# A change to a kernel

A Trainium2 kernel in raw Bass. Each change is traced through the code before it is run; then its result is given, and at the end why.

## The inputs

From the reference program:

~~~python
kernel_name = 'mk_vit_tower_d4_tok_img256_r4_57e772'
~~~

The reference program's inputs, by name, type and shape:

~~~text
x: float32 [128, 64, 64, 3]
L0_tok_input_grid: float32 [64, 64, 2]
L0_tok_P_w: float32 [5, 32]
L0_tok_P_b: float32 [32]
L0_tok_spec_wr: float32 [4, 32, 32, 16, 16]
L0_tok_spec_wi: float32 [4, 32, 32, 16, 16]
L0_tok_conv_w: float32 [4, 32, 32, 3, 3]
L0_tok_conv_b: float32 [4, 32]
L0_tok_Q1_w: float32 [32, 32]
L0_tok_Q1_b: float32 [32]
L0_tok_Q2_w: float32 [32, 1]
L0_tok_Q2_b: float32 [1]
L0_attn_Wq: float32 [64, 64]
L0_attn_bq: float32 [64]
L0_attn_Wk: float32 [64, 64]
L0_attn_bk: float32 [64]
L0_attn_Wv: float32 [64, 64]
L0_attn_bv: float32 [64]
L0_attn_Wl: float32 [64, 64]
L0_attn_bl: float32 [64]
L0_attn_gamma: float32 [64]
L0_attn_beta: float32 [64]
L0_ffn_ln1_w: float32 [64]
L0_ffn_ln2_w: float32 [64]
L0_ffn_wq: float32 [64, 64]
L0_ffn_wk: float32 [32, 64]
L0_ffn_wv: float32 [32, 64]
L0_ffn_wo: float32 [64, 64]
L0_ffn_router_w: float32 [8, 64]
L0_ffn_w1: float32 [8, 170, 64]
L0_ffn_w2: float32 [8, 64, 170]
L0_ffn_w3: float32 [8, 170, 64]
L1_attn_ln1_g: float32 [64]
L1_attn_ln1_b: float32 [64]
L1_attn_qkv_w: float32 [64, 192]
L1_attn_qkv_b: float32 [192]
L1_attn_bias_table: float32 [1023]
L1_attn_scale: float32 []
L1_attn_proj_w: float32 [64, 64]
L1_attn_proj_b: float32 [64]
L1_attn_ln2_g: float32 [64]
L1_attn_ln2_b: float32 [64]
L1_ffn_W1: float32 [64, 256]
L1_ffn_b1: float32 [256]
L1_ffn_Wg: float32 [256, 8]
L1_ffn_bg: float32 [8]
L1_ffn_Wd: float32 [8, 256, 64]
L1_ffn_bd: float32 [8, 64]
L2_attn_ln1_g: float32 [64]
L2_attn_ln1_b: float32 [64]
L2_attn_Wx: float32 [64, 256]
L2_attn_bx: float32 [256]
L2_attn_Wq: float32 [32, 4]
L2_attn_Wk: float32 [32, 4]
L2_attn_Wv: float32 [32, 32]
L2_attn_Wo: float32 [256, 64]
L2_attn_bo: float32 [64]
L2_attn_ln2_g: float32 [64]
L2_attn_ln2_b: float32 [64]
L2_attn_W1: float32 [64, 256]
L2_attn_b1: float32 [256]
L2_attn_W2: float32 [256, 64]
L2_attn_b2: float32 [64]
L2_ffn_sW1: float32 [64, 64]
L2_ffn_sb1: float32 [64]
L2_ffn_sW2: float32 [64, 128]
L2_ffn_sb2: float32 [128]
L2_ffn_sW3: float32 [128, 64]
L2_ffn_sb3: float32 [64]
L2_ffn_eW1: float32 [4, 64, 128]
L2_ffn_eb1: float32 [4, 128]
L2_ffn_eW2: float32 [4, 128, 64]
L2_ffn_eb2: float32 [4, 64]
L2_ffn_eW3: float32 [4, 64, 64]
L2_ffn_eb3: float32 [4, 64]
L2_ffn_gW: float32 [64, 4]
L2_ffn_gb: float32 [4]
L3_attn_Wq: float32 [64, 512]
L3_attn_Wk: float32 [64, 512]
L3_attn_Wv: float32 [64, 512]
L3_attn_Wo: float32 [512, 64]
L3_ffn_Wg: float32 [64, 8]
L3_ffn_bg: float32 [8]
L3_ffn_W1: float32 [8, 64, 128]
L3_ffn_b1: float32 [8, 128]
L3_ffn_W2: float32 [8, 128, 64]
L3_ffn_b2: float32 [8, 64]
~~~

## The kernel

This version passes the check below. Parts that the changes do not touch are left out, as marked.

~~~python
import numpy as np
import concourse.bass as bass
from concourse import mybir
from contextlib import ExitStack
F32 = mybir.dt.float32
ACT = mybir.ActivationFunctionType
ALU = mybir.AluOpType
AX = mybir.AxisListType
IMGS, ROWS, COLS, WID, LAYERS = 128, 64, 64, 32, 4
MX, MY = 16, 16
J = ROWS // 2
PIX = J * COLS
MODES = 2 * MX * MY
CH = 512
NCH = PIX // CH
PAIRS = IMGS // 2
KXT = 4
XT = IMGS * 6 // 128
ET = 1 + XT
# ... lines 20 to 25 stand in the diff
    a = np.arange(8)
    cls = [(px, py) for px in range(2) for py in range(2)]
    j, w = np.arange(16).reshape(4, 4), np.arange(32)
    fwd = np.zeros((4, 4, 32, 4, 2, 8, 8))
    inv = np.zeros((4, 8, 8, 2, 16, 32))
    for k, (px, py) in enumerate(cls):
        kx, ky = 2 * a + px, 2 * a + py
# ... lines 33 to 37 left out
    fwd = fwd.transpose(1, 2, 0, 3, 4, 5, 6).reshape(128, 4, 4, 128)
    inv = inv.reshape(4, 128, CH).transpose(1, 0, 2)
    kx = EVEN_FIRST
# ... lines 41 to 53 left out
def build_tokenizer(nc, x_pairs, grid_rows, embed_w, embed_b, spec_uv, conv_w, conv_b, q1_w, q1_b, q2_w, q2_b,
                    fwd_dram, inv_dram, tw_dram, eye_dram, tok, h_dram, g_dram, m_dram):
    with ExitStack() as ctx:
        sb = lambda n, s: ctx.enter_context(nc.sbuf_tensor(n, s, F32))
        pb = lambda n: ctx.enter_context(nc.psum_tensor(n, [128, CH], F32))
        sem = lambda n: ctx.enter_context(nc.semaphore(n))
        arena = sb("arena", [128, 2 * 8192])
# ... lines 61 to 69 stand in the diff
        eye = sb("eye", [128, 128])
        mode_tile = [sb(f"mode_tile{u}", [128, MX // KXT, 2, 64]) for u in range(2)]
        work = sb("work", [128, 9216])
        x_modes = work[:, 0:8192].rearrange("p (n m) -> p n m", m=MX * MY)
# ... lines 74 to 81 left out
        expand_bd = sb("expand_bd", [128, 128])
# ... lines 83 to 91 left out
        uv = [sb(f"uv{u}", [128, 2, MY, WID]) for u in range(2)]
        twid = [sb(f"twid{u}", [128, 8]) for u in range(2)]
# ... lines 94 to 102 left out
        mbank = [zbank[0], zbank[1], tbank[0], tbank[1]]
        xbank = [gbank[0], gbank[1], abank[0], abank[1]]
# ... lines 105 to 110 stand in the diff
        zeroed = sem("tiles_zeroed")
        zeroed_v = sem("borders_zeroed")
# ... lines 113 to 121 stand in the diff
        x_rows_in = [sem(f"x_rows_loaded{u}") for u in range(2)]
        expanded = sem("modes_expanded")
        expand_act = sem("expanded_copied_act")
        expand_dve = sem("expanded_copied_dve")
        x_conv_done = sem("x_conv_done")
        x_conv_ready = sem("x_conv_ready")
        rows_loaded = [sem(f"rows_loaded{u}") for u in range(2)]
        modes_loaded = [sem(f"modes_loaded{u}") for u in range(2)]
        z_done = sem("z_done")
# ... lines 131 to 135 left out
        h_new = sem("h_new")
# ... lines 137 to 139 left out
        cols_folded = sem("cols_folded")
        fwd_done = sem("fwd_done")
        g_ready = sem("g_ready")
        h_stored = [sem(f"h_stored{u}") for u in range(2)]
        g_stored = [sem(f"g_stored{u}") for u in range(2)]
# ... lines 145 to 150 left out
        quarter_in = [sem(f"quarter_loaded{u}") for u in range(2)]
        uv_in = [sem(f"uv_loaded{u}") for u in range(2)]
        part_ready = sem("partial_ready")
        mixw_ready = sem("mix_weights_ready")
        mix_done = sem("mix_done")
        mixed_act = sem("mixed_copied_act")
# ... lines 157 to 163 stand in the diff
                body(i)
        def over_layer(eng, body):
            body(0)
            with eng.Fori(1, NP - 1) as i:
                body(i)
            body(NP - 1)
        def over_head(eng, body):
            body(0)
            body(1)
# ... lines 173 to 178 stand in the diff
            return isinstance(n, int) and n == PAIRS - 1
# ... lines 180 to 215 stand in the diff
            sp.wait_ge(zeroed, NZERO)
            if t == 0:
# ... lines 218 to 223 stand in the diff
                nonlocal n
                sp.dma_start(dst, src).then_inc(consts, 16)
                n += 1
            load(inv[:], inv_dram)
            bias = lambda ap: ap.rearrange("(c o) -> c o", o=1)
            row = lambda ap: ap.rearrange("(o c) -> o c", o=1)
            for g in range(4):
# ... lines 231 to 242 stand in the diff
                    load(embed_t[part, at + 12 + k:at + 13 + k], bias(embed_w[k, :]))
                load(embed_t[part, at + 14:at + 15], bias(embed_b))
            for k in range(4):
                part = slice(32 * k, 32 * k + 32)
                load(q1_bias[part, :], bias(q1_b))
                load(q1_bd[part, part], q1_w)
                load(q2_bd[part, k:k + 1], q2_w)
# ... lines 250 to 298 stand in the diff
                    sp.dma_start(conv_bd[32 * (so + dy):32 * (so + dy) + 32, :, 32 * so:32 * so + 32],
                                 conv_w[bass.ds(l, 1), dy, :, :, :].rearrange("l c x o -> (l c) x o"))\
                        .then_inc(conv_in, 16)
            for k in range(4):
                sp.dma_start(conv_bias[32 * k:32 * k + 32, :],
                             conv_b[bass.ds(l, 1), :].rearrange("l (c o) -> (l c) o", o=1)).then_inc(conv_in, 16)
        NCONV = 10
        def sp_store_rows(sp, u, n, before):
            sp.wait_ge(h_new, NCH * (before + n + 1))
            sp.wait_ge(zeroed, NZERO)
            sp.dma_start(h_dram[bass.ds(n, 1), :, :, :, :].rearrange("a g s c n -> (a g s c) n"),
                         rows_out[u]).then_inc(h_stored[u], 16)
        def sp_store_modes(sp, u, n, before):
            sp.wait_ge(g_ready, before + n + 1)
            sp.wait_ge(zeroed, NZERO)
            sp.dma_start(g_dram[:, :, :, :, bass.ds(2 * n, 2), :].rearrange("s c r q a m -> a (s c) (r q) m"),
                         modes_out[u][:].rearrange("p (k m) -> p k m", k=8)).then_inc(g_stored[u], 16)
        def sp_store_tokens(sp, u, n):
            sp.wait_ge(tok_ready, n + 1)
            sp.wait_ge(zeroed, NZERO)
# ... lines 319 to 322 left out
        def sp_stores(sp, u, n, l):
            if warm(n):
                sp_store_modes(sp, u, n - 2, ET + PAIRS * l)
            if not is_first(n):
                sp_store_rows(sp, 1 - u, n - 1, PAIRS * l)
        def sp_last_stores(sp, l):
# ... lines 329 to 344 stand in the diff
                                 m_dram[bass.ds(n, 1), a, :, :].rearrange("x (t p) c -> p (x t) c", p=128))\
                        .then_inc(modes_loaded[u], 16)
            load_modes_of(0, 0)
            def body(i):
                for u in range(2):
                    n = 2 * i + u
                    if warm(n):
# ... lines 352 to 368 stand in the diff
                            sp.wait_ge(zeroed, NZERO)
                        load_modes_of(1 - u, n + 1)
                    if not last:
                        sp_stores(sp, u, n, l)
                    elif warm(n):
                        sp_store_tokens(sp, u, n - 2)
            over_layer(sp, body)
# ... lines 376 to 384 stand in the diff
                sp.wait_ge(mixed_dve, 32 * l + 2 * (kx + 1))
                sp.wait_ge(zeroed, NZERO)
                px, a = kx // 8, kx % 8
# ... lines 388 to 442 stand in the diff
                layer(l, "mid")
            layer(LAYERS - 1, "last")
            for u in range(2):
                sp.wait_ge(tok_stored[u], 64 * NP)
                sp.wait_ge(h_stored[u], 16 * NP * (LAYERS - 1))
                sp.wait_ge(g_stored[u], 16 * NP * (LAYERS - 1))
                sp.wait_ge(m_stored[u], 16 * 8 * LAYERS)
# ... lines 450 to 458 stand in the diff
            nc.gpsimd.memset(q1_bd[:], 0.0).then_inc(zeroed, 1)
            nc.gpsimd.memset(q2_bd[:], 0.0).then_inc(zeroed, 1)
            nc.gpsimd.memset(conv_bd[:], 0.0).then_inc(zeroed, 1)
        def before_layers(kind, l):
            return ET + PAIRS * l, PAIRS * l
        def pe_inverse(pe, u, i, l, k):
            n = 2 * i + u + PAIRS * l
            if k == 0:
                pe.wait_ge(modes_loaded[u], 32 * (i + NP * l + 1))
# ... lines 468 to 473 left out
        def pe_z(pe, u, i, kind, l, o):
            n = 2 * i + u
            before, layers = before_layers(kind, l)
            c, bank = ORDER[o], zbank[o % 2]
            cols = slice(CH * c, CH * c + CH)
            k = NCH * (n + layers) + o
            if not (isinstance(n, int) and NCH * n + o < 2):
# ... lines 481 to 487 stand in the diff
                                            rows[:, :, 0:COLS], start=True, stop=True)
                last.then_inc(z_done, 1)
                return
            if o == 0:
                pe.wait_ge(rows_loaded[u], 48 * (i + NP * (l - 1) + 1))
            grid = lambda ap: ap.rearrange("p (j w) -> p j w", w=COLS)
            out = [grid(bank[64 * a:64 * a + 64, :]) for a in range(2)]
            src = [grid(rows_in[u][:, a, cols]) for a in range(2)]
            for a in range(2):
                nc.tensor.matmul(out[a], conv_bd[:, 1, :], src[a], start=True, stop=False)
            for a in range(2):
                nc.tensor.matmul(out[a][:, :, 1:COLS], conv_bd[:, 0, :], src[a][:, :, 0:COLS - 1], start=False, stop=False)
            for a in range(2):
                last = nc.tensor.matmul(out[a][:, :, 0:COLS - 1], conv_bd[:, 2, :], src[a][:, :, 1:COLS],
                                        start=False, stop=True)
            last.then_inc(z_done, 1)
# ... lines 504 to 526 left out
        def pe_pair(pe, u, i, kind, l):
            n = 2 * i + u
            before, _ = before_layers(kind, l)
            first = isinstance(n, int) and n == 0
            fold = kind != "last"
            late = fold and not first
            following = not is_last(n)
# ... lines 534 to 547 stand in the diff
                next_inverse(1)
                pe_z(pe, u, i, kind, l, 3)
                pe_head(pe, u, n, 3)
                return
# ... lines 552 to 558 stand in the diff
            if late:
                pe_forward(pe, 1 - u, n - 1, before, 1)
            next_inverse(1)
            pe_z(pe, u, i, kind, l, 3)
# ... lines 563 to 567 left out
        def pe_head(pe, u, n, o):
            first = first_step(n, o)
            if first is not None:
# ... lines 571 to 575 left out
                rows = rows_out[u if o >= 2 else 1 - u]
# ... lines 577 to 597 left out
        def _(pe):
            def run(kind, l):
                def body(i):
                    for u in range(2):
# ... lines 602 to 638 stand in the diff
                            pe.wait_ge(mixed_act if y % 2 == 0 else mixed_dve, 32 * l + 2 * kx - 1 + y // 2)
                        for yy in range(4):
# ... lines 641 to 645 left out
                        last.then_inc(mix_done, 1)
# ... lines 647 to 650 left out
            pe.wait_ge(basis_in, 32)
# ... lines 652 to 660 left out
            for dx in range(3):
                last = nc.tensor.matmul(abank[0][32 * dx:32 * dx + 32, 0:64], embed_t[:], conv_bd[:, dx, :],
# ... lines 663 to 669 stand in the diff
                mix_out(l)
# ... lines 671 to 675 left out
        def _(act):
# ... lines 677 to 703 left out
            def pair(u, n, kind, l, i):
# ... lines 705 to 726 left out
            def run(kind, l):
# ... lines 728 to 731 left out
                if kind != "last":
                    turned_copy(PAIRS - 1 + before_layers(kind, l)[0], 1)
# ... lines 734 to 756 stand in the diff
                        for k, (so, r) in enumerate([(0, 0), (0, 1), (1, 0), (1, 1)]):
                            g = 4 * kx + k
                            if g >= 2:
                                act.wait_ge(mixw_ready, 64 * l + g - 1)
# ... lines 761 to 763 left out
                    if kx >= 1:
                        m = kx - 1
                        for y in (0, 2):
                            act.wait_ge(mix_done, 64 * l + 4 * m + y + 1)
                            if m >= 2:
# ... lines 769 to 774 stand in the diff
                if kind == "first":
                    act.wait_ge(x_conv_done, 1)
                    nc.scalar.activation(x_conv[0:96, :], abank[0][0:96, 0:64], ACT.Identity).then_inc(x_conv_ready, 1)
# ... lines 778 to 787 left out
        def _(dve):
# ... lines 789 to 806 left out
            def new_rows(u, n, kind, l, o):
                before, layers = before_layers(kind, l)
                g = n + before
                if o == 0 and (kind != "first" or warm(n)):
# ... lines 811 to 813 left out
                    elif warm(n):
                        dve.wait_ge(q1_done, NCH * (n - 1))
# ... lines 816 to 819 left out
                dve.wait_ge(z_done, k + 1)
# ... lines 821 to 824 left out
                nc.vector.scalar_tensor_tensor(out=out, in0=out, scalar=0.01, in1=out, op0=ALU.mult, op1=ALU.max)\
                    .then_inc(h_new, 1)
            def fold(u, g, q, h):
# ... lines 828 to 834 stand in the diff
                    up, low = (rows_out[u][:, CH * c:CH * c + CH] for c in (ORDER[2 * q], ORDER[2 * q + 1]))
                    out = [by_row[:, x, :] for x in range(2)]
                if not (isinstance(g, int) and g == 0 and q == 0):
                    dve.wait_ge(cols_folded, 2 * g + q)
                nc.vector.tensor_tensor(out[0], up, low, ALU.add)
                nc.vector.tensor_tensor(out[1], up, low, ALU.subtract).then_inc(rows_folded, 1)
# ... lines 841 to 862 left out
            def pair(u, n, kind, l, i):
# ... lines 864 to 922 left out
            def run(kind, l):
# ... lines 924 to 928 left out
                if kind == "last":
                    for o in range(NCH):
                        head(0, PAIRS, o, NP)
# ... lines 932 to 953 stand in the diff
                            dve.wait_ge(mix_done, 64 * l + 4 * (kx - 1))
                        dve.wait_ge(uv_in[v], 48 * (8 * l + kx // 2 + 1))
                        for k, (so, r) in enumerate([(0, 0), (0, 1), (1, 0), (1, 1)]):
                            dve.wait_ge(part_ready, 64 * l + 4 * kx + k + 1)
                            nc.vector.scalar_tensor_tensor(out=mix_w[v][:, :, r, so, :], in0=uv[v][:, 1 - r, :, :],
                                                           scalar=twid[v][:, 4 * so + 2 * r + 1:4 * so + 2 * r + 2],
                                                           in1=partial[k % 2][:], op0=ALU.mult, op1=ALU.add)\
                                .then_inc(mixw_ready, 1)
                    if kx >= 1:
                        m = kx - 1
                        for y in (1, 3):
                            dve.wait_ge(mix_done, 64 * l + 4 * m + y + 1)
# ... lines 966 to 978 stand in the diff
                if t >= 1:
# ... lines 980 to 982 left out
            dve.wait_ge(consts, 16 * NCONSTS)
# ... lines 984 to 1015 left out
    c["before"] = np.tile((e[None, :] < e[:, None]).astype(np.float32).reshape(1, 64), (128, 1))
# ... lines 1017 to 1026 left out
def block_weights(i):
    w = {}
    col = lambda v: np.asarray(v).reshape(-1, 1)
    row = lambda v: np.broadcast_to(np.asarray(v).reshape(1, -1), (128, np.asarray(v).size))
# ... lines 1031 to 1118 left out
def packed(parts):
    total = sum(np.asarray(v).shape[1] for v in parts.values())
    out, at, where = np.zeros((128, total), np.float32), 0, {}
# ... lines 1122 to 1195 left out
    def sem(self, stage, who):
        return self.sems[stage, who]
# ... lines 1198 to 1201 left out
    def __init__(self, signals, who, eng, stage, it, apart=False):
        self.s, self.who, self.eng, self.stage, self.it, self.apart = signals, who, eng, stage, it, apart
# ... lines 1204 to 1211 left out
def build_blocks(nc, tok, out_dram, weights_dram, consts_dram, where_w, where_c):
    with ExitStack() as ctx:
        sb = lambda n, s: ctx.enter_context(nc.sbuf_tensor(n, s, F32))
        sem = lambda n: ctx.enter_context(nc.semaphore(n))
        wts = sb("weights", [128, weights_dram.shape[1]])
        cst = sb("constants", [128, consts_dram.shape[1]])
        def W(name):
            src, where = (wts, where_w) if name in where_w else (cst, where_c)
            p, at, n = where[name]
# ... lines 1221 to 1235 left out
        banks = [ctx.enter_context(nc.psum_tensor(f"banks{u}", [128, 4, 512], F32)) for u in R]
# ... lines 1237 to 1243 left out
        eye = W("eye")
# ... lines 1245 to 1257 left out
        def moments_vector(d, tag, src, first=None):
# ... lines 1259 to 1281 left out
        def ln_vector(d, tag, src, dst, first=None):
# ... lines 1283 to 1315 left out
        def flip_tensor(p, tag, src, after, bank=0):
# ... lines 1317 to 1332 left out
        at = lambda t: 128 * (2 * (t % 2) + t // 2)
# ... lines 1334 to 1515 left out
        def l0f_tensor(p):
# ... lines 1517 to 1533 left out
            for u in R:
                p.need("act", "v", u)
                p.need("dve", "k", u)
                for b in range(BATCHES):
                    o = slice(64 * (b % 2), 64 * (b % 2) + 64)
                    for g in range(4):
                        rows = slice(32 * g, 32 * g + 16)
# ... lines 1541 to 1584 left out
            for j in range(NTILE + 1):
                if j < NTILE:
                    cols = slice(128 * j, 128 * j + 128)
# ... lines 1588 to 1718 left out
        def small_softmax(d, src, n, after, exp_step, at=96, who="pe", by_half=lambda ap: ap):
# ... lines 1720 to 1738 left out
        def small_exp(a, n, step, at=96):
# ... lines 1740 to 1784 left out
        def weigh_vector(d, t, bank, weight, n, after, bias=None):
# ... lines 1786 to 2376 left out
    scratch = lambda name, shape: nc.dram_tensor(name, shape, F32, kind="Internal").ap()
# ... lines 2378 to 2387 left out
~~~

## The check

Each version is built for the chip and then run in the instruction-level simulator with its race detector on. The run must end, and the outputs must be finite and agree with the reference within bounds. A version can fail by a data race, a semaphore race, a deadlock, NaN or inf, wrong values, a read of memory that it has not written, or a refusal by the build. The simulator fills memory that was never written with NaN and refuses most reads of bytes that still belong to an earlier tile.

## Change 1, to the kernel above

~~~diff
--- before.py
+++ after.py
@@ -20,6 +20,7 @@
 PITCH = COLS + 1
 PLANE = (J + 2) * PITCH + 1
 SPAN = (J - 1) * PITCH + COLS
+RUN = J * PITCH + 1
 ORDER = (0, 2, 1, 3)
 EVEN_FIRST = np.concatenate([np.arange(0, 16, 2), np.arange(1, 16, 2)])
 def tokenizer_constants():
@@ -61,9 +62,9 @@
         modes_q = [arena[:, 8192 * u:8192 * u + 8192].rearrange("p (n m) -> p n m", n=IMGS) for u in range(2)]
         rows_in = [arena[:, 4096 * u:4096 * u + 4096].rearrange("p (a n) -> p a n", a=2) for u in range(2)]
         rows_out = [arena[:, 8448 + 2048 * u:8448 + 2048 * u + 2048] for u in range(2)]
-        planes = [arena[:, 2304 * u:2304 * u + PLANE] for u in range(2)]
-        inner = [arena[:, 2304 * u + PITCH + 1:2304 * u + PITCH + 1 + J * PITCH]
-                 .rearrange("p (j w) -> p j w", w=PITCH)[:, :, 0:COLS] for u in range(2)]
+        planes = [arena[:, 2304 * t:2304 * t + PLANE] for t in range(ET)]
+        inner = [arena[:, 2304 * t + PITCH + 1:2304 * t + PITCH + 1 + J * PITCH]
+                 .rearrange("p (j w) -> p j w", w=PITCH)[:, :, 0:COLS] for t in range(ET)]
         x_rows = [arena[:, 4160 * u:4160 * u + 4160].rearrange("p (a n) -> p a n", a=2) for u in range(2)]
         fwd = sb("fwd_basis", [128, 4, 4, 128])
         inv = sb("inv_basis", [128, 4, CH])
@@ -105,6 +106,8 @@
         scratch = lambda name, shape: nc.dram_tensor(name, shape, F32, kind="Internal").ap()
         x_pad = scratch("x_pad", (PAIRS, 2, 2, 3, PLANE))
         grid_pad = scratch("grid_pad", (2, 3, PLANE))
+        x_slots = scratch("x_slots", (IMGS, 4, 3, RUN))
+        grid_slots = scratch("grid_slots", (4, 3, RUN))
         x_spec = scratch("x_spec", (IMGS, 6, 2, MX * MY))
         grid_spec = scratch("grid_spec", (6, 2, MX * MY))
         consts = sem("consts_loaded")
@@ -113,9 +116,9 @@
         conv_in = sem("conv_weights_loaded")
         q_ready = sem("q_bias_scaled")
         basis_in = sem("basis_loaded")
-        x_in = [sem(f"x_loaded{u}") for u in range(2)]
-        grid_in = sem("grid_loaded")
-        pad_stored = [sem(f"planes_stored{u}") for u in range(2)]
+        tile_in = [sem(f"tile_loaded{t}") for t in range(ET)]
+        pad_stored = sem("planes_stored")
+        slots_stored = sem("slots_stored")
         x_stored = [sem(f"x_modes_stored{u}") for u in range(2)]
         x_modes_in = sem("x_modes_loaded")
         grid_rows_in = sem("grid_rows_loaded")
@@ -157,7 +160,7 @@
         mixed_dve = sem("mixed_copied_dve")
         m_stored = [sem(f"m_stored{u}") for u in range(2)]
         NP = PAIRS // 2
-        NZERO = 9
+        NZERO = 6 + ET + 1
         def over_pairs(eng, body):
             body(0)
             with eng.Fori(1, NP) as i:
@@ -173,6 +176,8 @@
             with eng.Fori(2, NP - 1) as i:
                 body(i)
             body(NP - 1)
+        def expand_banks(q, i):
+            return xbank if q >= 2 or i % 2 == 0 else mbank
         def is_first(n):
             return isinstance(n, int) and n == 0
         def is_last(n):
@@ -180,36 +185,8 @@
         def warm(n):
             return not (isinstance(n, int) and n < 2)
         x_flat = x_pairs.rearrange("n p x -> (n p) x")
-        pad_flat = x_pad.rearrange("n a s c x -> (n a s c) x")
         spec_flat = x_spec.rearrange("g p r m -> (g p) (r m)")
         tile_buffer = lambda t: (t + 1) % 2
-        def sp_load_tile(sp, t):
-            u = tile_buffer(t)
-            if t == 0:
-                for s in range(2):
-                    sp.dma_start(inner[u][3 * s:3 * s + 2, :, :],
-                                 grid_rows[2 * s:2 * s + 2, :].rearrange("p (j w) -> p j w", w=COLS)).then_inc(grid_in, 16)
-                return
-            if t >= 2:
-                sp.wait_ge(pad_stored[u], 16 * (t // 2))
-                sp.wait_ge(zeroed, NZERO)
-                sp.wait_ge(cols_folded, 2 * (t - 1))
-                sp.wait_ge(zeroed, NZERO)
-            sp.dma_start(inner[u], x_flat[128 * (t - 1):128 * t, :].rearrange("p (j w) -> p j w", w=COLS))\
-                .then_inc(x_in[u], 16)
-        def tile_loaded(eng, t):
-            if t == 0:
-                eng.wait_ge(grid_in, 32)
-            else:
-                eng.wait_ge(x_in[tile_buffer(t)], 16 * ((t + 1) // 2) if t % 2 else 16 * (t // 2))
-        def sp_store_plane(sp, t):
-            u = tile_buffer(t)
-            tile_loaded(sp, t)
-            sp.wait_ge(zeroed, NZERO)
-            if t == 0:
-                sp.dma_start(grid_pad.rearrange("s k x -> (s k) x"), planes[u][0:6, :]).then_inc(pad_stored[u], 16)
-            else:
-                sp.dma_start(pad_flat[128 * (t - 1):128 * t, :], planes[u]).then_inc(pad_stored[u], 16)
         def sp_store_spectrum(sp, t):
             u = tile_buffer(t)
             sp.wait_ge(g_ready, t + 1)
@@ -218,6 +195,36 @@
                 sp.dma_start(grid_spec.rearrange("p r m -> p (r m)"), modes_out[u][0:6, :]).then_inc(x_stored[u], 16)
             else:
                 sp.dma_start(spec_flat[128 * (t - 1):128 * t, :], modes_out[u][:]).then_inc(x_stored[u], 16)
+        pad_flat = x_pad.rearrange("n a s c x -> (n a s c) x")
+        def sp_embed_loads(sp):
+            sp.wait_ge(zeroed, 3)
+            for s in range(2):
+                sp.dma_start(inner[0][3 * s:3 * s + 2, :, :],
+                             grid_rows[2 * s:2 * s + 2, :].rearrange("p (j w) -> p j w", w=COLS)).then_inc(tile_in[0], 16)
+            sp.dma_start(eye[:], eye_dram).then_inc(basis_in, 16)
+            for t in range(1, ET):
+                sp.wait_ge(zeroed, 2 + t)
+                sp.dma_start(inner[t], x_flat[128 * (t - 1):128 * t, :].rearrange("p (j w) -> p j w", w=COLS))\
+                    .then_inc(tile_in[t], 16)
+                if t == 1:
+                    sp.dma_start(fwd[:], fwd_dram).then_inc(basis_in, 16)
+        def tile_loaded(eng, t):
+            eng.wait_ge(tile_in[t], 32 if t == 0 else 16)
+        def sp_store_plane(sp, t):
+            tile_loaded(sp, t)
+            sp.wait_ge(zeroed, NZERO)
+            if t == 0:
+                sp.dma_start(grid_pad.rearrange("s k x -> (s k) x"), planes[t][0:6, :]).then_inc(pad_stored, 16)
+            else:
+                sp.dma_start(pad_flat[128 * (t - 1):128 * t, :], planes[t]).then_inc(pad_stored, 16)
+        def sp_slot(sp, slot):
+            start, rows = ROW_START[slot], ROW_SET[slot]
+            sp.wait_ge(pad_stored, 16 * ET)
+            sp.dma_start(x_slots[:, slot, :, :],
+                         x_pad[:, :, rows, :, start:start + RUN].rearrange("n a c x -> (n a) c x")).then_inc(slots_stored, 16)
+            sp.dma_start(grid_slots[slot, :, :], grid_pad[rows, :, start:start + RUN]).then_inc(slots_stored, 16)
+        ROW_SET = (1, 0, 1, 0)
+        ROW_START = (0, PITCH, PITCH, 2 * PITCH)
         def sp_constants(sp):
             n = 0
             def load(dst, src):
@@ -231,12 +238,12 @@
                 for ri in range(2):
                     for s in range(2):
                         cols = slice(64 * s + 32 * ri, 64 * s + 32 * ri + 32)
-                        at = 32 * g + 6 * ri + 3 * s
-                        load(expand_bd[at:at + 3, cols], embed_w[2:5, :])
-                        load(expand_bd[at + 12:at + 14, cols], embed_w[0:2, :])
-                        load(expand_bd[at + 14:at + 15, cols], row(embed_b))
+                        at = 32 * g + 6 * s + ri
+                        load(expand_bd[at:at + 5:2, cols], embed_w[2:5, :])
+                        load(expand_bd[at + 12:at + 15:2, cols], embed_w[0:2, :])
+                        load(expand_bd[at + 16:at + 17, cols], row(embed_b))
             for r in range(4):
-                part, at = slice(32 * r, 32 * r + 32), 3 * SLOT[r]
+                part, at = slice(32 * r, 32 * r + 32), 3 * r
                 for k in range(3):
                     load(embed_t[part, at + k:at + k + 1], bias(embed_w[2 + k, :]))
                 for k in range(2):
@@ -250,49 +257,36 @@
             load(q2_bias[:], q2_b.rearrange("(o c) -> o c", o=1).broadcast_to([128, 1]))
             assert n == NCONSTS, n
         NCONSTS = 1 + 48 + 24 + 12 + 1
-        SLOT = (0, 2, 1, 3)
-        ROW_SET = (1, 1, 0, 0)
-        ROW_START = (0, PITCH, PITCH, 2 * PITCH)
-        def sp_embed(sp):
-            sp.dma_start(fwd[:], fwd_dram).then_inc(basis_in, 16)
-            sp.dma_start(eye[:], eye_dram).then_inc(basis_in, 16)
-            sp.wait_ge(zeroed, 3)
-            sp_load_tile(sp, 1)
-            sp_load_tile(sp, 0)
-            sp.wait_ge(zeroed, NZERO)
-            sp_constants(sp)
+        def sp_embed_stores(sp):
             for t in range(ET):
                 sp_store_plane(sp, t)
-                if t >= 1:
-                    sp_store_spectrum(sp, t - 1)
-                if t + 2 < ET:
-                    sp_load_tile(sp, t + 2)
-            sp_store_spectrum(sp, ET - 1)
+                sp_store_spectrum(sp, t)
             for u in range(2):
                 sp.wait_ge(x_stored[u], 16 * ((ET + u) // 2))
-                sp.wait_ge(pad_stored[u], 16 * ((ET + u) // 2))
             for g in range(4):
-                for ri in range(2):
-                    at = 32 * g + 6 * ri
-                    sp.dma_start(x_modes[at:at + 6, :, :], x_spec[32 * g:32 * g + 32, :, ri, :].rearrange("g p m -> p g m"))\
-                        .then_inc(x_modes_in, 16)
-                    sp.dma_start(x_modes[at + 12:at + 18, :, :],
-                                 grid_spec[:, ri, :].unsqueeze(1).broadcast_to([6, 32, MX * MY])).then_inc(x_modes_in, 16)
-        def sp_grid_rows(sp):
-            sp.wait_ge(mix_done, 64)
-            for u in range(2):
-                for dx in range(3):
-                    for slot in range(4):
-                        at, start = 32 * dx + 12 + 3 * slot, ROW_START[slot] + dx
-                        plane = grid_pad[ROW_SET[slot], :, start:start + SPAN].unsqueeze(1).broadcast_to([3, 2, SPAN])
-                        sp.dma_start(x_rows[u][at:at + 3, :, 0:SPAN], plane).then_inc(grid_rows_in, 16)
+                at = 32 * g
+                sp.dma_start(x_modes[at:at + 12, :, :], x_spec[32 * g:32 * g + 32, :, :, :].rearrange("g p r m -> (p r) g m"))\
+                    .then_inc(x_modes_in, 16)
+                sp.dma_start(x_modes[at + 12:at + 24, :, :],
+                             grid_spec.rearrange("p r m -> (p r) m").unsqueeze(1).broadcast_to([12, 32, MX * MY]))\
+                    .then_inc(x_modes_in, 16)
+        def sp_grid_rows(sp, u):
+            for dx in range(3):
+                at = 32 * dx + 12
+                sp.dma_start(x_rows[u][at:at + 12, :, 0:SPAN],
+                             grid_slots.rearrange("r k x -> (r k) x")[:, dx:dx + SPAN].unsqueeze(1).broadcast_to([12, 2, SPAN])).then_inc(grid_rows_in, 16)
         def sp_x_rows(sp, u, n):
             for dx in range(3):
-                for slot in range(4):
-                    at, start = 32 * dx + 3 * slot, ROW_START[slot] + dx
-                    sp.dma_start(x_rows[u][at:at + 3, :, 0:SPAN],
-                                 x_pad[bass.ds(n, 1), :, ROW_SET[slot], :, start:start + SPAN]
-                                 .rearrange("n a c x -> (n c) a x")).then_inc(x_rows_in[u], 16)
+                sp.dma_start(x_rows[u][32 * dx:32 * dx + 12, :, 0:SPAN],
+                             x_slots[bass.ds(2 * n, 2), :, :, dx:dx + SPAN].rearrange("a r c x -> (r c) a x"))\
+                    .then_inc(x_rows_in[u], 16)
+        def sp_h_rows(sp, u, n):
+            pair = h_dram[bass.ds(n, 1), :, :, :, :]
+            sp.dma_start(rows_in[u][32:96, :, :], pair.rearrange("a g s c n -> (s c) (a g) n")).then_inc(rows_loaded[u], 16)
+            sp.dma_start(rows_in[u][0:32, :, COLS:PIX],
+                         pair[:, :, 1, :, 0:PIX - COLS].rearrange("a g c n -> c (a g) n")).then_inc(rows_loaded[u], 16)
+            sp.dma_start(rows_in[u][96:128, :, 0:PIX - COLS],
+                         pair[:, :, 0, :, COLS:PIX].rearrange("a g c n -> c (a g) n")).then_inc(rows_loaded[u], 16)
         def sp_conv_weights(sp, l):
             for so in range(2):
                 for dy in range(3):
@@ -329,16 +323,21 @@
             sp_store_modes(sp, 0, PAIRS - 2, ET + PAIRS * l)
             sp_store_rows(sp, 1, PAIRS - 1, PAIRS * l)
             sp_store_modes(sp, 1, PAIRS - 1, ET + PAIRS * l)
+        def sp_first_rows(sp, l, kind):
+            if kind == "first":
+                sp.wait_ge(mix_done, 48)
+                sp.wait_ge(slots_stored, 16 * 8)
+                sp_grid_rows(sp, 0)
+                sp_x_rows(sp, 0, 0)
+            else:
+                sp.wait_ge(zeroed_v, l)
+                sp.wait_ge(zeroed, NZERO)
+                sp_h_rows(sp, 0, 0)
         def sp_layer(sp, l, kind):
             last = kind == "last"
             for u in range(2):
                 sp.wait_ge(m_stored[u], 16 * 8 * (l + 1))
                 sp.wait_ge(zeroed, NZERO)
-            if kind == "first":
-                sp_grid_rows(sp)
-            else:
-                sp.wait_ge(zeroed_v, l)
-            sp.wait_ge(zeroed, NZERO)
             def load_modes_of(u, n):
                 for a in range(2):
                     sp.dma_start(mode_tile[u][:, :, a, :],
@@ -352,17 +351,12 @@
                         sp.wait_ge(z_done, NCH * (l * PAIRS + n - 1))
                         sp.wait_ge(zeroed, NZERO)
                     if kind == "first":
-                        sp_x_rows(sp, u, n)
-                    else:
-                        pair = h_dram[bass.ds(n, 1), :, :, :, :]
-                        sp.dma_start(rows_in[u][32:96, :, :], pair.rearrange("a g s c n -> (s c) (a g) n"))\
-                            .then_inc(rows_loaded[u], 16)
-                        sp.dma_start(rows_in[u][0:32, :, COLS:PIX],
-                                     pair[:, :, 1, :, 0:PIX - COLS].rearrange("a g c n -> c (a g) n"))\
-                            .then_inc(rows_loaded[u], 16)
-                        sp.dma_start(rows_in[u][96:128, :, 0:PIX - COLS],
-                                     pair[:, :, 0, :, COLS:PIX].rearrange("a g c n -> c (a g) n"))\
-                            .then_inc(rows_loaded[u], 16)
+                        if isinstance(n, int) and n == 1:
+                            sp_grid_rows(sp, 1)
+                        if not is_first(n):
+                            sp_x_rows(sp, u, n)
+                    elif not is_first(n):
+                        sp_h_rows(sp, u, n)
                     if not is_last(n):
                         if not is_first(n):
                             sp.wait_ge(a_done, 2 * (PAIRS * l + n))
@@ -376,9 +370,40 @@
             if last:
                 for u in range(2):
                     sp_store_tokens(sp, u, PAIRS - 2 + u)
-            else:
-                sp_last_stores(sp, l)
-        def sp_mix(sp, l, first):
+        def sp_load_weights(sp, l, kx):
+            v = kx % 2
+            if kx >= 2:
+                sp.wait_ge(mixw_ready, 64 * l + 4 * (kx - 1))
+                sp.wait_ge(zeroed, NZERO)
+            for s in range(2):
+                sp.dma_start(uv[v][64 * s:64 * s + 64, :, :, :].rearrange("p a y o -> p (a y o)"),
+                             spec_uv[bass.ds(l, 1), kx, :, :].rearrange("l p n -> (l p) n"))\
+                    .then_inc(uv_in[v], 16)
+            sp.dma_start(twid[v][:], tw_dram[kx, :, :]).then_inc(uv_in[v], 16)
+        def sp_load_quarter(sp, q, imgs):
+            for s in range(2):
+                for ri in range(2):
+                    p = 64 * s + 32 * ri
+                    sp.dma_start(modes_q[q % 2][p:p + 32, imgs, :].rearrange("p n m -> p (n m)"),
+                                 g_dram[s, :, ri, q, imgs, :].rearrange("c n m -> c (n m)")).then_inc(quarter_in[q % 2], 16)
+        def sp_turn_of_layers(sp, l):
+            sp.wait_ge(z_done, NCH * PAIRS * l)
+            sp.wait_ge(zeroed, NZERO)
+            for u in range(2):
+                sp.wait_ge(g_stored[u], 16 * (NP * l - 1))
+                sp.wait_ge(zeroed, NZERO)
+            sp_load_quarter(sp, 0, slice(0, IMGS - 4))
+            sp_last_stores(sp, l - 1)
+            sp_load_weights(sp, l, 0)
+            for u in range(2):
+                sp.wait_ge(g_stored[u], 16 * NP * l)
+                sp.wait_ge(zeroed, NZERO)
+            sp_load_quarter(sp, 0, slice(IMGS - 4, IMGS))
+            sp_conv_weights(sp, l)
+            for u in range(2):
+                sp.wait_ge(h_stored[u], 16 * NP * l)
+                sp.wait_ge(zeroed, NZERO)
+        def sp_mix(sp, l, kind):
             def store_mixed(kx):
                 sp.wait_ge(mixed_act, 32 * l + 2 * (kx + 1))
                 sp.wait_ge(zeroed, NZERO)
@@ -388,55 +413,34 @@
                 rows = m_dram[:, :, 256 * px:256 * px + 256, :].rearrange("n g (y a b) c -> (n g) y a (b c)", y=2, a=8)
                 sp.dma_start(rows[:, :, a, :], mixed[kx % 2][:].rearrange("p (y n) -> p y n", y=2))\
                     .then_inc(m_stored[kx % 2], 16)
-            def load_weights(kx):
-                v = kx % 2
-                if kx >= 2:
-                    sp.wait_ge(mixw_ready, 64 * l + 4 * (kx - 1))
-                    sp.wait_ge(zeroed, NZERO)
-                for s in range(2):
-                    sp.dma_start(uv[v][64 * s:64 * s + 64, :, :, :].rearrange("p a y o -> p (a y o)"),
-                                 spec_uv[bass.ds(l, 1), kx, :, :].rearrange("l p n -> (l p) n"))\
-                        .then_inc(uv_in[v], 16)
-                sp.dma_start(twid[v][:], tw_dram[kx, :, :]).then_inc(uv_in[v], 16)
-            def load_modes(q, part):
-                s, ri = part // 2, part % 2
-                p = 64 * s + 32 * ri
-                sp.dma_start(modes_q[q % 2][p:p + 32, :, :], g_dram[s, :, ri, q, :, :]).then_inc(quarter_in[q % 2], 16)
-            load_weights(0)
-            stored = not first
-            if stored:
-                for u in range(2):
-                    sp.wait_ge(g_stored[u], 16 * NP * l)
-                    sp.wait_ge(zeroed, NZERO)
-                    sp.wait_ge(h_stored[u], 16 * NP * l)
-                    sp.wait_ge(zeroed, NZERO)
-                for part in range(4):
-                    load_modes(0, part)
             for kx in range(MX):
-                q, part = kx // 4, kx % 4
                 if kx >= 1:
-                    load_weights(kx)
+                    sp_load_weights(sp, l, kx)
+                if kind == "first" and kx in (2, 4, 6, 8):
+                    sp_slot(sp, kx // 2 - 1)
                 if kx >= 2:
                     store_mixed(kx - 2)
-                if stored and q < 3:
-                    if part == 0 and q >= 1:
-                        sp.wait_ge(mix_done, 64 * l + 16 * q)
+                if kind != "first" and kx % 4 == 0 and kx < 12:
+                    if kx >= 4:
+                        sp.wait_ge(mix_done, 64 * l + 4 * kx)
                         sp.wait_ge(zeroed, NZERO)
-                    load_modes(q + 1, part)
+                    sp_load_quarter(sp, kx // 4 + 1, slice(0, IMGS))
+            sp_first_rows(sp, l, kind)
             store_mixed(MX - 2)
             store_mixed(MX - 1)
         block = ctx.enter_context(nc.Block())
         @block.sync
         def _(sp):
-            sp_embed(sp)
+            sp_embed_loads(sp)
+            sp.wait_ge(zeroed, NZERO)
+            sp_constants(sp)
+            sp_conv_weights(sp, 0)
+            sp_load_weights(sp, 0, 0)
+            sp_embed_stores(sp)
             def layer(l, kind):
                 if kind != "first":
-                    sp.wait_ge(z_done, NCH * PAIRS * l)
-                    sp.wait_ge(zeroed, NZERO)
-                    sp.wait_ge(h_new, NCH * PAIRS * l)
-                    sp.wait_ge(zeroed, NZERO)
-                sp_conv_weights(sp, l)
-                sp_mix(sp, l, kind == "first")
+                    sp_turn_of_layers(sp, l)
+                sp_mix(sp, l, kind)
                 sp_layer(sp, l, kind)
             layer(0, "first")
             with sp.Fori(1, LAYERS - 1) as l:
@@ -450,9 +454,10 @@
         @block.gpsimd
         def _(pool):
             nc.gpsimd.memset(planes[0], 0.0).then_inc(zeroed, 1)
-            nc.gpsimd.memset(planes[1], 0.0).then_inc(zeroed, 1)
-            pool.wait_ge(zeroed, 2)
-            nc.gpsimd.memset(inner[1], 1.0).then_inc(zeroed, 1)
+            pool.wait_ge(zeroed, 1)
+            nc.gpsimd.memset(inner[0], 1.0).then_inc(zeroed, 1)
+            for t in range(1, ET):
+                nc.gpsimd.memset(planes[t], 0.0).then_inc(zeroed, 1)
             nc.gpsimd.memset(expand_bd[:], 0.0).then_inc(zeroed, 1)
             nc.gpsimd.memset(embed_t[:], 0.0).then_inc(zeroed, 1)
             nc.gpsimd.memset(x_conv[:], 0.0).then_inc(zeroed, 1)
@@ -481,7 +486,9 @@
                 pe.wait_ge(z_full, k - 1)
             if kind == "first":
                 if o == 0:
-                    pe.wait_ge(x_rows_in[u], 192 * (i + 1))
+                    pe.wait_ge(x_rows_in[u], 48 * (i + 1))
+                    if isinstance(n, int) and n < 2:
+                        pe.wait_ge(grid_rows_in, 48 * (n + 1))
                 for a in range(2):
                     rows = x_rows[u][:, a, 8 * PITCH * c:8 * PITCH * c + 8 * PITCH].rearrange("p (j w) -> p j w", w=PITCH)
                     last = nc.tensor.matmul(bank[64 * a:64 * a + 64, :].rearrange("p (j w) -> p j w", w=COLS), x_conv[:],
@@ -534,14 +541,16 @@
             def next_inverse(k):
                 if following:
                     pe_inverse(pe, 1 - u, i + u, l, k)
+            pe_z(pe, u, i, kind, l, 0)
             if first:
+                pe_z(pe, u, i, kind, l, 1)
                 pe_inverse(pe, u, i, l, 0)
                 pe_inverse(pe, u, i, l, 1)
-            pe_z(pe, u, i, kind, l, 0)
             if not fold:
                 pe_head(pe, u, n, 0)
                 next_inverse(0)
-                pe_z(pe, u, i, kind, l, 1)
+                if not first:
+                    pe_z(pe, u, i, kind, l, 1)
                 pe_head(pe, u, n, 1)
                 pe_z(pe, u, i, kind, l, 2)
                 pe_head(pe, u, n, 2)
@@ -552,7 +561,8 @@
             if late:
                 pe_forward(pe, 1 - u, n - 1, before, 0)
             next_inverse(0)
-            pe_z(pe, u, i, kind, l, 1)
+            if not first:
+                pe_z(pe, u, i, kind, l, 1)
             if late:
                 pe_flip(pe, n - 1, before, 1)
             pe_z(pe, u, i, kind, l, 2)
@@ -602,37 +612,40 @@
                         pe_pair(pe, u, i, kind, l)
                 over_layer(pe, body)
                 pe_last(pe, kind, l)
-            def expand(q):
-                for i in range(4):
-                    n = 4 * q + i
-                    if n == 0:
-                        pe.wait_ge(consts, 16 * NCONSTS)
-                        pe.wait_ge(x_modes_in, 16 * 16)
-                        pe.wait_ge(g_ready, ET)
-                    else:
-                        pe.wait_ge(expand_act, n)
-                        pe.wait_ge(expand_dve, n)
-                    for g in range(4):
-                        rows = slice(32 * g, 32 * g + 24)
-                        last = nc.tensor.matmul(xbank[g][:], expand_bd[rows, :],
-                                                x_modes[rows, 8 * i:8 * i + 8, 64 * q:64 * q + 64], start=True, stop=True)
-                    last.then_inc(expanded, 1)
+            def expand(q, i):
+                n = 4 * q + i
+                if n == 0:
+                    pe.wait_ge(consts, 16 * NCONSTS)
+                    pe.wait_ge(x_modes_in, 16 * 8)
+                    pe.wait_ge(g_ready, ET)
+                elif n >= 2:
+                    pe.wait_ge(expand_act, n - 1 if q < 2 else n)
+                    pe.wait_ge(expand_dve, n - 1 if q < 2 else n)
+                banks = expand_banks(q, i)
+                for g in range(4):
+                    rows = slice(32 * g, 32 * g + 24)
+                    last = nc.tensor.matmul(banks[g][:], expand_bd[rows, :],
+                                            x_modes[rows, 8 * i:8 * i + 8, 64 * q:64 * q + 64], start=True, stop=True)
+                last.then_inc(expanded, 1)
             def mix(l, first):
                 if not first:
                     pe.wait_ge(h_new, NCH * PAIRS * l)
                 pe.wait_ge(turned_copied, 2 * ET + 2 * PAIRS * l)
                 if first:
-                    expand(0)
-                    expand(1)
+                    for q in range(2):
+                        for i in range(4):
+                            expand(q, i)
                 for kx in range(MX):
                     q = kx // 4
-                    if first and kx in (6, 10):
-                        expand(kx // 4 + 1)
+                    if first and 4 <= kx < 12:
+                        expand(q + 1, kx % 4)
                     if kx % 4 == 0 and first:
-                        pe.wait_ge(expand_act, 4 * (q + 1))
-                        pe.wait_ge(expand_dve, 4 * (q + 1))
+                        pe.wait_ge(expand_act, max(8, 4 * (q + 1)))
+                        pe.wait_ge(expand_dve, max(8, 4 * (q + 1)))
+                    elif kx % 4 == 0 and q % 2 == 0:
+                        pe.wait_ge(quarter_in[0], 16 * (12 * (l - 1) + (8 if q == 0 else 12)))
                     elif kx % 4 == 0:
-                        pe.wait_ge(quarter_in[q % 2], 16 * 4 * (2 * (l - 1) + q // 2 + 1))
+                        pe.wait_ge(quarter_in[1], 16 * (8 * (l - 1) + (4 if q == 1 else 8)))
                     pe.wait_ge(mixw_ready, 64 * l + 4 * (kx + 1))
                     for y in range(4):
                         if kx >= 1:
@@ -663,7 +676,6 @@
                                         start=True, stop=True)
             last.then_inc(x_conv_done, 1)
             pe.wait_ge(x_conv_ready, 1)
-            pe.wait_ge(grid_rows_in, 16 * 24)
             run("first", 0)
             with pe.Fori(1, LAYERS - 1) as l:
                 mix(l, False)
@@ -734,23 +746,21 @@
                 else:
                     scaled(PAIRS, 0)
                     scaled(PAIRS, 1)
-            def expand_copy(q):
+            def expand_copy(q, i):
                 if q >= 2:
                     act.wait_ge(mix_done, 16 * (q - 1))
-                for i in range(4):
-                    act.wait_ge(expanded, 4 * q + i + 1)
-                    for g in range(2):
-                        at = 32 * g + 8 * i
-                        last = nc.scalar.activation(modes_q[q % 2][:, at:at + 8, :].rearrange("p n m -> p (n m)"),
-                                                    xbank[g][:], ACT.Identity)
-                    last.then_inc(expand_act, 1)
+                act.wait_ge(expanded, 4 * q + i + 1)
+                for g in range(2):
+                    at = 32 * g + 8 * i
+                    last = nc.scalar.activation(modes_q[q % 2][:, at:at + 8, :].rearrange("p n m -> p (n m)"),
+                                                expand_banks(q, i)[g][:], ACT.Identity)
+                last.then_inc(expand_act, 1)
             def mix(l, first):
                 if first:
-                    expand_copy(0)
-                    expand_copy(1)
+                    for q in range(2):
+                        for i in range(4):
+                            expand_copy(q, i)
                 for kx in range(MX + 1):
-                    if first and kx in (6, 10):
-                        expand_copy(kx // 4 + 1)
                     if kx < MX:
                         v = kx % 2
                         act.wait_ge(uv_in[v], 48 * (8 * l + kx // 2 + 1))
@@ -769,6 +779,8 @@
                                 act.wait_ge(m_stored[m % 2], 16 * (8 * l + m // 2))
                             nc.scalar.activation(mixed[m % 2][:, CH * y:CH * y + CH], mbank[y][:], ACT.Identity)\
                                 .then_inc(mixed_act, 1)
+                    if first and 4 <= kx < 12:
+                        expand_copy(kx // 4 + 1, kx % 4)
             def layer(l, kind):
                 mix(l, kind == "first")
                 act.wait_ge(conv_in, 16 * NCONV * (l + 1))
@@ -828,7 +840,7 @@
                 if h is None:
                     if q == 0:
                         tile_loaded(dve, g)
-                    up, low = (inner[u][:, 8 * c:8 * c + 8, :] for c in (ORDER[2 * q], ORDER[2 * q + 1]))
+                    up, low = (inner[g][:, 8 * c:8 * c + 8, :] for c in (ORDER[2 * q], ORDER[2 * q + 1]))
                     out = [by_row[:, x, :].rearrange("p (j w) -> p j w", w=COLS) for x in range(2)]
                 else:
                     dve.wait_ge(h_new, NCH * h + 2 * q + 2)
@@ -932,22 +944,21 @@
                 else:
                     g, stores = late_part(1, PAIRS - 1, kind, l, NP - 1)
                     modes_copy(1, g, stores)
-            def expand_copy(q):
+            def expand_copy(q, i):
                 if q >= 2:
                     dve.wait_ge(mix_done, 16 * (q - 1))
-                for i in range(4):
-                    dve.wait_ge(expanded, 4 * q + i + 1)
-                    for g in range(2, 4):
-                        at = 32 * g + 8 * i
-                        last = nc.vector.tensor_copy(modes_q[q % 2][:, at:at + 8, :].rearrange("p n m -> p (n m)"), xbank[g][:])
-                    last.then_inc(expand_dve, 1)
+                dve.wait_ge(expanded, 4 * q + i + 1)
+                for g in range(2, 4):
+                    at = 32 * g + 8 * i
+                    last = nc.vector.tensor_copy(modes_q[q % 2][:, at:at + 8, :].rearrange("p n m -> p (n m)"),
+                                                 expand_banks(q, i)[g][:])
+                last.then_inc(expand_dve, 1)
             def mix(l, first):
                 if first:
-                    expand_copy(0)
-                    expand_copy(1)
+                    for q in range(2):
+                        for i in range(4):
+                            expand_copy(q, i)
                 for kx in range(MX + 1):
-                    if first and kx in (6, 10):
-                        expand_copy(kx // 4 + 1)
                     if kx < MX:
                         v = kx % 2
                         if kx >= 2:
@@ -966,13 +977,14 @@
                             if m >= 2:
                                 dve.wait_ge(m_stored[m % 2], 16 * (8 * l + m // 2))
                             nc.vector.tensor_copy(mixed[m % 2][:, CH * y:CH * y + CH], mbank[y][:]).then_inc(mixed_dve, 1)
+                    if first and 4 <= kx < 12:
+                        expand_copy(kx // 4 + 1, kx % 4)
+                    if not first and kx == 13:
+                        for u in range(2):
+                            nc.vector.memset(rows_in[u][0:32, :, 0:COLS], 0.0)
+                            last = nc.vector.memset(rows_in[u][96:128, :, PIX - COLS:PIX], 0.0)
+                        last.then_inc(zeroed_v, 1)
                 dve.wait_ge(mix_done, 64 * (l + 1))
-                if first:
-                    return
-                for u in range(2):
-                    nc.vector.memset(rows_in[u][0:32, :, 0:COLS], 0.0)
-                    last = nc.vector.memset(rows_in[u][96:128, :, PIX - COLS:PIX], 0.0)
-                last.then_inc(zeroed_v, 1)
             for t in range(ET):
                 u = tile_buffer(t)
                 fold(u, t, 0, None)
~~~

### Trace

1. Hunks in diff order.
 - `RUN = 32*65+1 = 2081`. `planes`/`inner` become ET=7 tiles in `arena` at pitch 2304. `x_slots`/`grid_slots` are new DRAM scratch.
 - Semaphores: `tile_in[0..6]`, one `pad_stored`, and `slots_stored` replace `x_in`, `grid_in` and the pair of `pad_stored`. NZERO = 14.
 - `expand_banks` alternates `xbank`/`mbank`. Embed loads, stores and slot copies are rewritten, and `expand_bd`/`embed_t` rows are renumbered.
 - `sp_grid_rows` is split by u. `sp_first_rows`, `sp_turn_of_layers` and `sp_load_quarter` are new.
 - Pool memsets 7 planes. PE runs z(0) and z(1) before the first inverse. Expansion is interleaved at kx 4..11 on PE, ACT and DVE. The DVE border memset moves to kx 13.

2. Space and bounds. PLANE = 34*65+1 = 2211, and the last plane ends at 6*2304+2211 = 16035, below 16384. A slot's largest start is 130, and 130+2081 = 2211, exact. `dx+SPAN` = 2+2079 = 2081 = RUN, also exact.

3. Zeroing. The memsets are planes[0], inner[0], six more planes and six others, so 14 = `6 + ET + 1`. `planes[t]` is number 2+t, which matches `sp.wait_ge(zeroed, 2 + t)`. The overwrite of `inner[0]` follows `pool.wait_ge(zeroed, 1)`.

4. Row renumbering. Spectrum rows are `(p r)`, with p = 3s+c, so the row is 6s+2c+ri. `at:at+5:2` gives three rows, `at+12:at+15:2` two, and `at+16` the bias. The old slots mapped r = 0..3 through (0,2,1,3) to sets 1,0,1,0 and starts 0,P,P,2P. The new tables list exactly that with `3 * r`. Values agree; NCONSTS still counts 48.

5. Expand banks. n=0 uses xbank and n=1 mbank. n=2 waits for count 1, so the copy of n=0 is done; n=7 waits for 6, covering n=5. n=8 waits for 8. Mix at kx=0 writes mbank after `max(8, 4)` = 8, so all odd copies are out. At kx=5, expand n=9 needs count 9, given at the end of iteration kx=4 on ACT and DVE. Those need mix kx=3, already issued. At kx=12 the wait is 16, met by the copies at kx=11. No cycle appears.

6. Turn of layers. At l=1, `16 * (NP * l - 1)` = 496 per u covers pairs 0..61, which are images 0..123, and the load takes `slice(0, IMGS - 4)`. The last four images follow the 512 wait. `quarter_in[0]` takes 8+4 DMAs per layer and `quarter_in[1]` takes 4+4. PE waits for 8 and 12, and for 4 and 8, matching. Quarter 0 covers arena 0..8191 and does not touch `rows_out` at 8448; quarter 1 follows the `h_stored` waits. Does `sp_conv_weights` lack its old `h_new` wait? `sp_last_stores` waits `h_new` for the last row, so that is covered.

7. Border memset at kx=13. DVE has waited `mix_done` 64l+52, so mix kx=12 is done and quarter 2 in modes_q[0] was read before it. `zeroed_v` reaches l, and SP waits for it before `sp_h_rows`.

8. First rows. `mix_done` 48 frees modes_q[0], and x_rows[0] ends at 4160. x_rows[1] reaches 8320, inside modes_q[1], but it is loaded after all of `m_stored`. z(0) and z(1) now write zbank without waiting for modes. Whether the last DVE copy of mbank[1] is ordered before them lies in the left-out body of `mix_out`; nothing is concluded from that.

9. `grid_rows_in`. `sp_grid_rows(sp, 0)` adds 48 and, at n=1, `sp_grid_rows(sp, 1)` adds another 48. PE waits `48 * (n + 1)`, so 48 at n=0. Is the second batch issued only after the first is complete or after PE's wait? On SP between them stand `x_slots` loads, mixed stores, the `m_stored` waits and mode loads; none waits on `grid_rows_in`. By semaphore alone, increments of the second batch could fill the first 48. The Trainium skill's DMA page says a semaphore increment is a strongly ordered write, landing after every earlier write of that engine. A full `m_stored` from a 128-partition store, using 16 engines, therefore implies the first batch landed. Silicon is covered that way, but no semaphore edge says so; this is a semaphore race if only semaphores count.

10. Arena reuse after embedding. The removed lines include, before the x_modes loads, `sp.wait_ge(pad_stored[u], 16 * ((ET + u) // 2))`. The replacement waits only `x_stored[u]`. The first `pad_stored` wait is now in `sp_slot`, at SP's kx=2. Who overwrites the planes before then? `expand_copy(0, i)` and `expand_copy(1, i)` on ACT and DVE write modes_q[0] and modes_q[1], which is the whole arena, planes 0..6 included. Their chain is `expanded`, from PE after `x_modes_in` 128 and `g_ready` 7.

11. Does that chain cover the plane stores? `x_modes_in` follows the `x_stored` waits, and `x_stored` counts only spectrum DMAs. The DMA reading `planes[6]`, arena 13824..16034, increments only `pad_stored`. SP issued it before spectrum 6, but issue order is not completion. DVE's fold of tile 6 reads beside that DMA and, of the DMAs, waits only for its load.

12. Could queue behaviour stand in? The DMA page states that on one queue of one SDMA engine, once a later descriptor completes an earlier one has finished reading. Plane and spectrum stores of 128 partitions use the same 16 engines, so on silicon the reads would probably be over. That page still names the completion semaphore as the ordering a kernel author has. A detector following semaphore edges sees an unordered DMA read and ACT write of the same bytes. Whether it credits queue order is not shown.

13. Weighing. Counts, bounds, values and the new bank rotation hold. Two edges are missing: plane-store reads against the expand copies (step 10) and the shared `grid_rows_in` count (step 9). Both are saved only by queue order. The plane overwrite comes first in time, during expansion. The forecast is a data race on the arena between the plane stores and the expand copies, with a pass possible if the detector credits one queue's order.

Verdict before the run: it fails with a data race (chance of passing: 39 in 100).

### Result

The version failed with a semaphore race.

~~~text
SemaphoreRace: SP (I-402) increments semaphore 118:grid_rows_loaded from 48 to 64 and is not ordered after PE (I-2315)'s wait for it >= 48, which can be met by SP (I-378) (incremented it to 16), SP (I-379) (incremented it to 32), SP (I-380) (incremented it to 48) and also by SP (I-379) (incremented it to 32), SP (I-380) (incremented it to 48) and this update: on hardware the wait may pass after either.
~~~

## Trying a fix

Step 9 found this fault: `sp_grid_rows(sp, 0)` is I-378 to I-380, I-402 opens `sp_grid_rows(sp, 1)`, and I-2315 waits for 48. SP must see 48 before the second batch, ordering I-402 after every counted increment; waiting there leaves the early first load in place.

~~~diff
--- before.py
+++ after.py
@@ -353,4 +353,5 @@
                     if kind == "first":
                         if isinstance(n, int) and n == 1:
+                            sp.wait_ge(grid_rows_in, 48)
                             sp_grid_rows(sp, 1)
                         if not is_first(n):
~~~

The first batch gives exactly 3 times 16, so SP's new wait needs nothing from PE and cannot deadlock. The remaining increments then lead to 96, PE's count for pair 1. The plane-store reads of step 10 stay covered only by ring order through the later spectrum stores, and the first use of `zbank` rests on the left-out `mix_out`. Either could surface now, but a pass is more likely. Chance of passing: 73 in 100.

The patched version passed the check.

The pass confirms that SP's wait before the second batch removes the race; the patched version was not run on a chip. The patch cures the fault and keeps the split. It holds SP's row loads for pair 1, and all that SP issues after them, until the first batch has landed. "SP must see 48" is too strong: a semaphore for each `u`, as `x_rows_in` has, would also separate the counts.

## Why change 1 failed

The settled rule for a wait for at least a count decides the case: an increment that the wait did not count is safe when it is ordered after the wait, or after the increments that the wait counted. Before the change, one wait for `16 * 24` took in all 24 DMAs, so no increment lay outside its count.

On a chip harm is unlikely (not run). The mixed stores follow the first batch on SP's queue. With 128 partitions on both sides they should use 16 engines. The DMA page says an increment lands only after every earlier write of its engine, so full `m_stored` implies the first batch landed. The checker did not take this as ordering I-402 after the first batch's increments.

The trace in hindsight. Step 9 found the pair and the unprotected wait, down to "none waits on `grid_rows_in`", but left it conditional: "if only semaphores count". Step 13 then ranked it behind the plane stores. Two batches of 48 against a wait for 48, with no SP wait before n = 1 on PE's progress past that wait or on the first batch's count, already pointed to a semaphore race.

Step 13 took the plane-store reads of steps 10 to 12 for the first fault, and that was wrong. The patched version keeps those lines, with only `x_stored` before the `x_modes` loads, and the check accepts it. The page quoted in step 12 also answers it: a later completed descriptor on the same queue and engine means the earlier one has finished reading. Each 128-partition plane store is followed by a 128-partition spectrum store on SP, and `x_stored` waits for that one. The page's advice to wait on the completion semaphore concerns a DMA that reads what another wrote, not this overwrite after a read.

To carry over. When a change splits one batch of DMAs into two on one semaphore and the consumer waits for a partial count, check that the second batch is issued only after that wait has passed or after the increments it counts have arrived; a queue order that lands the data first did not satisfy this check.
